# A change to a kernel

A Trainium2 kernel in Tile. Each change is traced through the code before it is run; then its result is given, and at the end why.

## The inputs

From the reference program:

~~~python
kernel_name = 'mk_hybrid_d1_jaxref_r8_591ad9'
~~~

The reference program's inputs, by name, type and shape:

~~~text
L0_attn_a_hidden_states: float32 [8, 512, 128]
L0_attn_a_ln_weight: float32 [128]
L0_attn_a_ln_bias: float32 [128]
L0_attn_a_k_weight: float32 [512, 128]
L0_attn_a_q_weight: float32 [512, 128]
L0_attn_a_bias: float32 [128]
L0_attn_b_w_qkv: float32 [384, 128]
L0_attn_b_w_out: float32 [128, 128]
L0_ffn_gate_w: float32 [128, 8]
L0_ffn_gate_b: float32 [8]
L0_ffn_w1: float32 [8, 128, 512]
L0_ffn_b1: float32 [8, 512]
L0_ffn_w2: float32 [8, 512, 128]
L0_ffn_b2: float32 [8, 128]
L0_ffn_ws1: float32 [128, 512]
L0_ffn_bs1: float32 [512]
L0_ffn_ws2: float32 [512, 128]
L0_ffn_bs2: float32 [128]
~~~

## The kernel

This version passes the check below.

~~~python
import math
from contextlib import ExitStack
import concourse.bass as bass
import concourse.tile as tile
from concourse import mybir
from concourse.masks import make_identity
from concourse._compat import with_exitstack
F32 = mybir.dt.float32
F32R = mybir.dt.float32r
BF16 = mybir.dt.bfloat16
I32 = mybir.dt.int32
AF = mybir.ActivationFunctionType
ALU = mybir.AluOpType
AX = mybir.AxisListType
PSUM = bass.MemoryType.PSUM
SP = mybir.EngineType.SP
PE = mybir.EngineType.PE
ACT = mybir.EngineType.Activation
DVE = mybir.EngineType.DVE
POOL = mybir.EngineType.Pool
P = 128
NB = 8
T = 4
S = P * T
NT = NB * T
TOK = NB * S
I = 512
IC = I // P
E = 8
HID = 512
HC = HID // P
NH = 16
HD = P // NH
RT = 256
NTILE = 2 * TOK // RT + E - 1
REG = TOK + RT
ROWS = E * REG + (E - 1) * RT
CX = P + 2
PR = RT * E // P
YROWS = 2 * TOK + 4 * P * PR
W_2 = HID
B_2 = W_2 + HID
B_1 = B_2 + P
NW = B_1 + HC
S_MAX = 1.0 - 1e-06
LN_EPS = 1e-05
LN2_EPS = 1e-12
THREE = ((0, 0), (0, 1), (1, 0))
@with_exitstack
def model_kernel(
    ctx: ExitStack,
    tc: tile.TileContext,
    hidden: bass.AP,
    ln_w: bass.AP,
    ln_b: bass.AP,
    k_w: bass.AP,
    q_w: bass.AP,
    a_bias: bass.AP,
    w_qkv: bass.AP,
    w_out: bass.AP,
    gate_w: bass.AP,
    gate_b: bass.AP,
    w1: bass.AP,
    b1: bass.AP,
    w2: bass.AP,
    b2: bass.AP,
    ws1: bass.AP,
    bs1: bass.AP,
    ws2: bass.AP,
    bs2: bass.AP,
    out: bass.AP,
):
    nc = tc.nc
    const = ctx.enter_context(tc.tile_pool(name="const", bufs=1))
    work = ctx.enter_context(tc.tile_pool(name="work", bufs=2))
    small = ctx.enter_context(tc.tile_pool(name="small", bufs=3))
    ps_mm = ctx.enter_context(tc.tile_pool(name="ps_mm", bufs=3, space=PSUM))
    ps_y = ctx.enter_context(tc.tile_pool(name="ps_y", bufs=2, space=PSUM))
    ps_tr = ctx.enter_context(tc.tile_pool(name="ps_tr", bufs=2, space=PSUM))
    ps_one = ctx.enter_context(tc.tile_pool(name="ps_one", bufs=1, space=PSUM))
    def fixed(shape, name, dt=F32):
        return const.tile(shape, dt, tag=name, name=name)
    pairs = [fixed([P, 2, T, P], f"x{g}") for g in range(NB // 2)]
    x = [pairs[b // 2][:, b % 2] for b in range(NB)]
    def load_x(b):
        nc.sync.dma_start(out=x[b], in_=hidden[b].rearrange("(p t) d -> p t d", t=T))
    load_x(0)
    kw = fixed([P, IC, P], "kw")
    nc.sync.dma_start(out=kw, in_=k_w.rearrange("(p c) d -> p c d", c=IC))
    load_x(1)
    lnw_bc = fixed([P, P], "lnw_bc")
    nc.sync.dma_start(out=lnw_bc, in_=ln_w.partition_broadcast(P))
    lnb_bc = fixed([P, P], "lnb_bc")
    nc.sync.dma_start(out=lnb_bc, in_=ln_b.partition_broadcast(P))
    bias_bc = fixed([P, P], "bias_bc")
    nc.sync.dma_start(out=bias_bc, in_=a_bias.partition_broadcast(P))
    qw = fixed([P, IC, P], "qw")
    nc.sync.dma_start(out=qw, in_=q_w.rearrange("(p c) d -> p c d", c=IC))
    for b in range(2, NB):
        load_x(b)
    gw_sb = fixed([P, E], "gw_sb")
    nc.sync.dma_start(out=gw_sb, in_=gate_w)
    gb_bc = fixed([P, E], "gb_bc")
    nc.sync.dma_start(out=gb_bc, in_=gate_b.partition_broadcast(P))
    b1_rows = fixed([(E + 1) * HC, P], "b1_rows")
    nc.sync.dma_start(out=b1_rows[: E * HC], in_=b1.rearrange("e (c p) -> (e c) p", p=P))
    nc.sync.dma_start(out=b1_rows[E * HC :], in_=bs1.rearrange("(c p) -> c p", p=P))
    ws1_sb = work.tile([P, HID], F32, tag="xn", name="ws1_sb")
    nc.sync.dma_start(out=ws1_sb, in_=ws1)
    ws2_sb = fixed([P, HC, P], "ws2_sb")
    nc.sync.dma_start(out=ws2_sb, in_=ws2.rearrange("(c p) d -> p c d", p=P))
    wr = fixed([P, E, NW], "wr")
    nc.sync.dma_start(out=wr[:, :, :W_2], in_=w1.rearrange("e d f -> d e f"))
    for e in range(E):
        nc.sync.dma_start(
            out=wr[:, e, W_2:B_2].rearrange("p (c d) -> p c d", c=HC),
            in_=w2[e].rearrange("(c p) d -> p c d", p=P),
        )
        nc.sync.dma_start(out=wr[:, e, B_2:B_1], in_=b2[e].partition_broadcast(P))
    bs2_bc = fixed([P, P], "bs2_bc")
    nc.sync.dma_start(out=bs2_bc, in_=bs2.partition_broadcast(P))
    wqkv_rows = fixed([P, 3, P], "wqkv_rows")
    nc.sync.dma_start(out=wqkv_rows, in_=w_qkv.rearrange("(j p) d -> p j d", p=P))
    wout_rows = fixed([P, P], "wout_rows")
    nc.sync.dma_start(out=wout_rows, in_=w_out)
    ident = fixed([P, P], "ident")
    make_identity(nc, ident)
    def constant(value, name, n=1):
        t = fixed([P, n], name)
        nc.gpsimd.memset(t, value)
        return t
    one = constant(1.0, "one")
    half = constant(-0.5, "half", 2 * T)
    zero = constant(0.0, "zero")
    scrap = fixed([P, 1], "scrap")
    alpha = (2.0 / math.pi) ** 1.125
    sq_bias = constant(alpha * math.pi / 4.0, "sq_bias")
    def within(t, first, last):
        for base, channel, pattern in (first, last):
            nc.gpsimd.affine_select(
                out=t, in_=t, compare_op=ALU.is_ge, fill=0.0, base=base,
                pattern=pattern, channel_multiplier=channel,
            )
    def numbers(shape, pattern, name, base=0, channel=0):
        t = fixed(shape, name)
        nc.gpsimd.iota(
            t, pattern=pattern, base=base, channel_multiplier=channel,
            allow_small_or_imprecise_dtypes=True,
        )
        return t
    before = fixed([P, P], "before", BF16)
    nc.gpsimd.memset(before, 1.0)
    nc.gpsimd.affine_select(
        out=before, in_=before, compare_op=ALU.is_ge, fill=0.0, base=-1,
        pattern=[[1, P]], channel_multiplier=-1,
    )
    ones = fixed([P, P], "ones", BF16)
    nc.gpsimd.memset(ones, 1.0)
    rank = numbers([P, E], [[-1, E]], "rank", base=E)
    expert = numbers([P, E], [[1, E]], "expert")
    region = numbers([P, E], [[REG, E]], "region")
    limits = numbers([P, TOK // RT], [[RT, TOK // RT]], "limits")
    tiles = numbers([P, NTILE], [[1, NTILE]], "tiles")
    tile_row = numbers([P, NTILE], [[RT, NTILE]], "tile_row")
    token2 = numbers([P, NB, T], [[2 * S, NB], [2, T]], "token2", channel=2 * T)
    upto = fixed([P, E, E], "upto")
    nc.gpsimd.memset(upto, 1.0)
    nc.gpsimd.affine_select(
        out=upto, in_=upto, compare_op=ALU.is_ge, fill=0.0, base=0,
        pattern=[[1, E], [-1, E]], channel_multiplier=0,
    )
    mask = fixed([P, NH, HD], "mask")
    nc.gpsimd.memset(mask, 1.0)
    within(mask, (0, 1, [[-HD, NH], [0, HD]]), (HD - 1, -1, [[HD, NH], [0, HD]]))
    own = fixed([P, E], "own")
    nc.gpsimd.memset(own, 1.0)
    within(own, (0, 1, [[-P // E, E]]), (P // E - 1, -1, [[P // E, E]]))
    row0 = numbers([P, 1], [[0, 1]], "row0", channel=PR)
    shift = fixed([P, E], "shift")
    nc.vector.tensor_scalar(shift, expert, float(REG - RT), None, op0=ALU.mult)
    nc.vector.tensor_mul(shift, shift, own)
    pad0 = fixed([P, 1], "pad0")
    nc.vector.tensor_reduce(pad0, shift, AX.X, ALU.add)
    nc.vector.tensor_add(pad0, pad0, row0)
    pad = fixed([P, PR, CX], "pad")
    nc.gpsimd.memset(pad, 0.0)
    to2 = numbers([P, PR], [[2, PR]], "to2", base=2 * (TOK + P * PR), channel=2 * PR)
    nc.vector.tensor_copy(pad[:, :, P], to2)
    xs = [nc.dram_tensor(f"xs{i}", [ROWS, CX], F32).ap() for i in range(2)]
    ys = [nc.dram_tensor(f"ys{i}", [YROWS, P], F32).ap() for i in range(2)]
    for i in range(2):
        nc.sync.dma_start(
            out=xs[i][E * REG :].rearrange("(p r) c -> p r c", r=PR),
            in_=pad[: (E - 1) * RT // PR],
        )
    nc.vector.tensor_scalar_add(pad[:, :, P], to2, float(-2 * P * PR))
    def transposes(sources, name):
        n = sources[0].shape[0]
        pt = ps_tr.tile([P, S], F32, tag="tr", name=f"tr_{name}")
        for j, src in enumerate(sources):
            nc.tensor.transpose(pt[:, j * P : j * P + n], src, ident[:n, :n])
        return pt[:, : (len(sources) - 1) * P + n]
    def parts(dst, src):
        nc.scalar.copy(dst[:, 0], src)
        nc.vector.tensor_sub(dst[:, 1], src, dst[:, 0].bitcast(F32))
    def inverse_root(r, src, floor=None):
        if floor is not None:
            nc.vector.tensor_scalar_max(r, src, floor)
            src = r
        nc.gpsimd.tensor_tensor(r, src, half[:, : r.shape[-1]], op=ALU.pow)
    def column(what, name, n=T):
        return small.tile([P, n], F32, tag=f"{what}{n}", name=f"{what}_{name}")
    def stats(srcs, name):
        n = len(srcs)
        st = small.tile([P, n, 6], F32, tag=f"bnst{n}", name=f"st_{name}")
        mv = small.tile([P, n, 2], F32, tag=f"mv{n}", name=f"mv_{name}")
        for i, src in enumerate(srcs):
            nc.vector.bn_stats(st[:, i], src)
        for i in range(n):
            nc.vector.bn_aggr(mv[:, i], st[:, i])
        return mv
    def inverse_std(mv, name):
        r = column("rstd", name, mv.shape[1])
        nc.vector.tensor_scalar_add(r, mv[:, :, 1], LN_EPS)
        inverse_root(r, r)
        return r
    def normalise(engine, dsts, srcs, mv, r):
        for i, (dst, src) in enumerate(zip(dsts, srcs)):
            engine.tensor_scalar(
                dst, src, mv[:, i, 0:1], r[:, i : i + 1], op0=ALU.subtract, op1=ALU.mult
            )
    def tokens(t, blocks):
        return [t[:, j, i] for j in range(len(blocks)) for i in range(T)]
    kT = fixed([P, IC, P], "kT")
    def keys():
        ksq = spool.tile([P, IC, P], F32, tag="sq", name="ksq", bufs=1)
        nc.scalar.activation(ksq, kw, AF.Square)
        kss = column("ss", "k")
        nc.vector.tensor_reduce(kss, ksq, AX.X, ALU.add)
        rk = column("rn", "k")
        inverse_root(rk, kss, 1e-24)
        yield
        for c in range(IC):
            nc.vector.tensor_scalar_mul(kw[:, c], kw[:, c], rk[:, c : c + 1])
        nc.vector.tensor_copy(
            kT.rearrange("p c i -> p (c i)"), transposes([kw[:, c] for c in range(IC)], "k")
        )
        yield
    def queries(g):
        n = 2 * T
        wide = [P, 2, T, P]
        name = f"q{g}"
        q = spool.tile(wide, F32, tag="q", name=f"q_{g}", bufs=2)
        nc.vector.tensor_sub(q, pairs[g], pairs[g][:, :, :, 0:1].to_broadcast(wide))
        rows = tokens(q, range(2))
        mv = stats(rows, name)
        r = column("rstd", name, n)
        nc.vector.tensor_scalar(
            r, mv[:, :, 1], LN2_EPS, LN2_EPS * LN_EPS, op0=ALU.mult, op1=ALU.add
        )
        nc.vector.tensor_add(r, r, mv[:, :, 1])
        inverse_root(r, r)
        nc.vector.tensor_add(
            pairs[g], pairs[g], bias_bc[:, None, None, :].to_broadcast(wide)
        )
        yield
        normalise(nc.gpsimd, rows, rows, mv, r)
        nc.gpsimd.tensor_mul(q, q, lnw_bc[:, None, None, :].to_broadcast(wide))
        nc.gpsimd.tensor_add(q, q, lnb_bc[:, None, None, :].to_broadcast(wide))
        yield
        sq = spool.tile([P, P], F32, tag="sq1", name=f"sqq_{g}", bufs=1)
        ss = column("ss", name, n)
        for i, row in enumerate(rows):
            nc.vector.scalar_tensor_tensor(
                sq, in0=row, scalar=1.0, in1=row, op0=ALU.mult, op1=ALU.mult,
                accum_out=ss[:, i : i + 1],
            )
        rq = column("rn", name, n)
        inverse_root(rq, ss, 1e-24)
        yield
        nc.vector.tensor_mul(
            q.rearrange("p j t d -> p (j t) d"), q.rearrange("p j t d -> p (j t) d"),
            rq[:, :, None].to_broadcast([P, n, P]),
        )
        qT = spool.tile([P, 2, S], F32, tag="qT", name=f"qT_{g}", bufs=1)
        for j in range(2):
            nc.scalar.copy(qT[:, j], transposes(rows[j * T : (j + 1) * T], f"q{g}_{j}"))
        yield
        for j in range(2):
            b = 2 * g + j
            us[b] = spool.tile([P, IC, S], F32, tag="u", name=f"u_{b}", bufs=3)
            for c in range(IC):
                s_ps = ps_mm.tile([P, S], F32, tag="mm", name=f"s_{b}_{c}")
                nc.tensor.matmul(s_ps, lhsT=kT[:, c], rhs=qT[:, j], start=True, stop=True)
                nc.vector.tensor_scalar(
                    us[b][:, c], s_ps, -S_MAX, S_MAX, op0=ALU.max, op1=ALU.min
                )
            yield
    us = {}
    def logs(b):
        v = spool.tile([P, IC, S], F32, tag="v", name=f"v_{b}", bufs=2)
        nc.scalar.activation(v, us[b], AF.Ln, bias=one, scale=1.0)
        nc.scalar.activation(us[b], us[b], AF.Ln, bias=one, scale=-1.0)
        return v
    def log_ratio(b, v):
        nc.vector.tensor_sub(us[b], v, us[b])
    def angle(b):
        nc.scalar.activation(us[b], us[b], AF.Tanh, scale=0.25)
        nc.scalar.activation(us[b], us[b], AF.Arctan)
    def power(b, v, i):
        if i == 0:
            nc.scalar.activation(v, us[b], AF.Square, bias=sq_bias, scale=alpha)
        elif i < 3:
            nc.scalar.activation(v, v, AF.Square)
        else:
            nc.vector.scalar_tensor_tensor(
                v, in0=us[b], scalar=math.pi / 4.0, in1=v, op0=ALU.add, op1=ALU.mult
            )
    def mixed(b, v):
        x_ps = ps_y.tile([P, T, P], F32, tag="y", name=f"xps_{b}")
        for t in range(T):
            for c in range(IC):
                nc.tensor.matmul(
                    x_ps[:, t], lhsT=v[:, c, t * P : (t + 1) * P], rhs=qw[:, c],
                    start=(c == 0), stop=(c == IC - 1),
                )
        yield
        sq = spool.tile([P, T, P], F32, tag="sq", name=f"sqx_{b}", bufs=1)
        nc.scalar.activation(sq, x_ps, AF.Square)
        yield
        ss = column("ss", f"x{b}")
        nc.vector.tensor_reduce(ss, sq, AX.X, ALU.add)
        rx = column("rn", f"x{b}")
        inverse_root(rx, ss, 1e-24)
        yield
        for t in range(T):
            nc.vector.scalar_tensor_tensor(
                x[b][:, t], in0=x_ps[:, t], scalar=rx[:, t : t + 1], in1=x[b][:, t],
                op0=ALU.mult, op1=ALU.add,
            )
        yield
    b1T = fixed([P, (E + 1) * HC], "b1T")
    wqkvT = fixed([P, 3, P], "wqkvT")
    woutT = fixed([P, P], "woutT")
    gw_hl = fixed([P, 2, E], "gw_hl", F32R)
    ws1_hl = fixed([P, 2, HID], "ws1_hl", F32R)
    def lay_out():
        parts(gw_hl, gw_sb)
        parts(ws1_hl, ws1_sb)
        nc.vector.tensor_copy(b1T, transposes([b1_rows], "b1"))
        nc.vector.tensor_copy(
            wr[:, :, B_1:], b1T[:, : E * HC].rearrange("p (e c) -> p e c", c=HC)
        )
        nc.gpsimd.tensor_add(
            wr[:, :, B_2:B_1], wr[:, :, B_2:B_1], bs2_bc[:, None, :].to_broadcast([P, E, P])
        )
        nc.scalar.copy(
            wqkvT.rearrange("p j d -> p (j d)"),
            transposes([wqkv_rows[:, j] for j in range(3)], "wqkv"),
        )
        nc.vector.tensor_copy(woutT, transposes([wout_rows], "wout"))
    mid = ctx.enter_context(tc.tile_pool(name="mid", bufs=2))
    tops = fixed([P, 2, NT], "tops")
    probs = fixed([P, 2, NT], "probs")
    count = fixed([P, E], "count", BF16)
    x_hl = {}
    def scatter(group, dst, rows, src):
        i = nc.gpsimd.indirect_dma_start(
            out=dst[:], out_offset=bass.IndirectOffsetOnAxis(ap=rows, axis=0),
            in_=src, in_offset=None,
        ).ins
        tc.declare_no_dep(i, group=group, reason="each row is written once")
        tc.add_to_no_dep_group(group, i)
    def dispatch(layer, g):
        name = f"{layer}_{g}"
        n = 2 * T
        if g == 0:
            nc.vector.memset(count, 0.0)
        srcs = tokens(pairs[g], range(2))
        mv = stats(srcs, name)
        r = inverse_std(mv, name)
        yield
        xn = mid.tile([P, n, CX], F32, tag="xn", name=f"xn_{name}", bufs=2)
        dsts = [xn[:, i, :P] for i in range(n)]
        normalise(nc.gpsimd, dsts, srcs, mv, r)
        nc.gpsimd.tensor_scalar(
            xn[:, :, P], token2[:, 2 * g : 2 * g + 2].rearrange("p j t -> p (j t)"),
            1.0, None, op0=ALU.mult,
        )
        yield
        for j in range(2):
            b = 2 * g + j
            x_hl[b] = mid.tile([P, 2, S], F32R, tag="hl", name=f"hl_{layer}_{b}", bufs=4)
            parts(x_hl[b], transposes(dsts[j * T : (j + 1) * T], f"{layer}_{b}"))
            yield
        full = [P, n, E]
        ps = ps_one.tile([P, 3, n * E], F32, tag="one", name=f"one_{name}")
        lg_ps = ps[:, :2].rearrange("p a n -> p (a n)").rearrange("p (t n) -> p t n", t=n)
        for t in range(n):
            for i in range(2):
                nc.tensor.matmul(
                    lg_ps[:, t],
                    lhsT=x_hl[2 * g + t // T][:, i, t % T * P : (t % T + 1) * P],
                    rhs=gw_hl.rearrange("p a e -> p (a e)"), start=(i == 0), stop=(i == 1),
                )
        yield
        lg = small.tile(full, F32, tag="lg", name=f"lg_{name}")
        nc.vector.tensor_add(lg, lg_ps[:, :, :E], gb_bc[:, None, :].to_broadcast(full))
        nc.vector.tensor_add(lg, lg, lg_ps[:, :, E:])
        oh = small.tile([P, 2, n, E], F32, tag="oh", name=f"oh_{name}")
        def first_largest(k):
            top = tops[:, k, g * n : (g + 1) * n]
            nc.vector.tensor_reduce(top, lg, AX.X, ALU.max)
            nc.vector.tensor_tensor(
                oh[:, k], lg, top[:, :, None].to_broadcast(full), ALU.is_equal
            )
            nc.vector.tensor_mul(oh[:, k], oh[:, k], rank[:, None, :].to_broadcast(full))
            best = column("best", f"{name}_{k}", n)
            nc.vector.tensor_reduce(best, oh[:, k], AX.X, ALU.max)
            nc.vector.tensor_tensor(
                oh[:, k], oh[:, k], best[:, :, None].to_broadcast(full), ALU.is_equal
            )
        first_largest(0)
        nc.vector.scalar_tensor_tensor(
            lg, in0=oh[:, 0], scalar=-3e38, in1=lg, op0=ALU.mult, op1=ALU.add
        )
        first_largest(1)
        both = small.tile(full, BF16, tag="both", name=f"both_{name}")
        nc.vector.tensor_add(both, oh[:, 0], oh[:, 1])
        pre = small.tile(full, BF16, tag="pre", name=f"pre_{name}")
        nc.vector.tensor_copy(pre[:, 0], count)
        for t in range(n - 1):
            nc.vector.tensor_add(pre[:, t + 1], pre[:, t], both[:, t])
        nc.vector.tensor_add(count, pre[:, n - 1], both[:, n - 1])
        place = ps[:, 2]
        nc.tensor.matmul(
            place, lhsT=before, rhs=both.rearrange("p t e -> p (t e)"), start=True, stop=False
        )
        nc.tensor.matmul(
            place, lhsT=ones, rhs=pre.rearrange("p t e -> p (t e)"), start=False, stop=True
        )
        first = small.tile(full, F32, tag="first", name=f"first_{name}")
        nc.vector.tensor_mul(first, oh[:, 0], expert[:, None, :].to_broadcast(full))
        nc.vector.tensor_reduce(xn[:, :, P + 1], first, AX.X, ALU.add)
        yield
        row = small.tile(full, F32, tag="row", name=f"row_{name}")
        nc.vector.tensor_add(
            row, place.rearrange("p (t e) -> p t e", t=n),
            region[:, None, :].to_broadcast(full),
        )
        sel = small.tile([P, 2, n, E], F32, tag="sel", name=f"sel_{name}")
        nc.vector.tensor_mul(sel, oh, row[:, None].to_broadcast([P, 2, n, E]))
        rows = small.tile([P, 2, n], I32, tag="rows", name=f"rows_{name}")
        with nc.allow_low_precision(reason="whole numbers, one of them not zero"):
            nc.vector.tensor_reduce(rows, sel, AX.X, ALU.add)
        yield
        for t in range(n):
            for k in range(2):
                scatter(f"to_experts{layer}", xs[layer], rows[:, k, t : t + 1], xn[:, t])
        yield
    def shared(layer, b):
        name = f"{layer}_{b}"
        hl = x_hl[b]
        hT = mid.tile([P, HC, S], F32, tag="hTs", name=f"hTs_{name}")
        for c in range(HC):
            h_ps = ps_mm.tile([P, S], F32, tag="mm", name=f"hs_{name}_{c}")
            for n, (i, j) in enumerate(THREE):
                nc.tensor.matmul(
                    h_ps, lhsT=ws1_hl[:, i, c * P : (c + 1) * P], rhs=hl[:, j],
                    start=(n == 0), stop=(n == 2),
                )
            i = E * HC + c
            nc.scalar.activation(hT[:, c], h_ps, AF.Gelu, bias=b1T[:, i : i + 1])
            yield
        y_ps = ps_y.tile([P, T, P], F32, tag="y", name=f"ysh_{name}")
        for t in range(T):
            for c in range(HC):
                nc.tensor.matmul(
                    y_ps[:, t], lhsT=hT[:, c, t * P : (t + 1) * P], rhs=ws2_sb[:, c],
                    start=(c == 0), stop=(c == HC - 1),
                )
            if t % 2:
                yield
        nc.vector.tensor_add(x[b], y_ps, x[b])
        yield
    def table(layer):
        def fresh(shape, what, dt=F32):
            return small.tile(shape, dt, tag=what, name=f"{what}_{layer}", bufs=1)
        c_ps = ps_one.tile([P, E], F32, tag="one", name=f"c_{layer}")
        nc.tensor.matmul(c_ps, lhsT=ones, rhs=count, start=True, stop=True)
        cnt = fresh([P, E], "cnt")
        nc.vector.tensor_copy(cnt, c_ps)
        pads = fresh([P, E], "pads")
        nc.vector.tensor_mul(pads, cnt, own)
        pad1 = fresh([P, 1], "pad1")
        nc.vector.tensor_reduce(pad1, pads, AX.X, ALU.add)
        pad_row = fresh([P, 1], "pad_row", I32)
        nc.vector.tensor_add(pad_row, pad1, pad0)
        scatter(f"to_experts{layer}", xs[layer], pad_row, pad.rearrange("p r c -> p (r c)"))
        M = TOK // RT
        over = fresh([P, E, M], "over")
        nc.vector.tensor_tensor(
            over, cnt[:, :, None].to_broadcast([P, E, M]),
            limits[:, None, :].to_broadcast([P, E, M]), ALU.is_gt,
        )
        nt = fresh([P, E], "nt")
        nc.vector.tensor_reduce(nt, over, AX.X, ALU.add)
        ends = fresh([P, E, E], "ends")
        nc.vector.tensor_mul(ends, upto, nt[:, None, :].to_broadcast([P, E, E]))
        end = fresh([P, E], "end")
        nc.vector.tensor_reduce(end, ends, AX.X, ALU.add)
        full = [P, NTILE, E]
        past = fresh(full, "past")
        nc.vector.tensor_tensor(
            past, tiles[:, :, None].to_broadcast(full), end[:, None, :].to_broadcast(full),
            ALU.is_ge,
        )
        of = fresh([P, NTILE], "of")
        nc.vector.tensor_reduce(of, past, AX.X, ALU.add)
        nc.vector.tensor_mul(past, past, nt[:, None, :].to_broadcast(full))
        begin = fresh([P, NTILE], "begin")
        nc.vector.tensor_reduce(begin, past, AX.X, ALU.add)
        where = fresh([P, 2, NTILE], "where", I32)
        nc.vector.tensor_scalar_min(where[:, 0], of, float(E - 1))
        r = fresh([P, NTILE], "r")
        nc.vector.scalar_tensor_tensor(
            r, in0=of, scalar=float(REG), in1=tile_row, op0=ALU.mult, op1=ALU.add
        )
        nc.vector.scalar_tensor_tensor(
            where[:, 1], in0=begin, scalar=float(-RT), in1=r, op0=ALU.mult, op1=ALU.add
        )
        return of, where
    def routed(layer, of, where, ring):
        def fetch(i):
            why = "computed on the chip, in range for any counts"
            r = nc.values_load(
                where[0:1, 1, i : i + 1], engines=[SP], min_val=0, max_val=ROWS - RT,
                skip_runtime_bounds_check_because=why,
            )
            e = nc.values_load(
                where[0:1, 0, i : i + 1], engines=[SP], min_val=0, max_val=E - 1,
                skip_runtime_bounds_check_because=why,
            )
            xt = ring.tile([P, 2, CX], F32, tag="xt", name=f"xt_{layer}_{i}", bufs=5)
            nc.sync.dma_start(
                out=xt, in_=xs[layer][bass.ds(r, RT)].rearrange("(p j) c -> p j c", j=2)
            )
            ws = ring.tile([P, NW], F32, tag="ws", name=f"ws_{layer}_{i}", bufs=5)
            nc.sync.dma_start(out=ws, in_=wr[:, bass.ds(e, 1)].rearrange("p a n -> p (a n)"))
            return xt, ws
        def output_part(i, j, xt, ws, hT, y_ps, y):
            for c in range(HC):
                nc.tensor.matmul(
                    y_ps[:, j], lhsT=hT[:, c, j * P : (j + 1) * P],
                    rhs=ws[:, W_2 + c * P : W_2 + (c + 1) * P],
                    start=(c == 0), stop=(c == HC - 1),
                )
        def send(i, j, ws, y_ps, y, to):
            nc.vector.tensor_add(y[:, j], y_ps[:, j], ws[:, B_2:B_1])
            scatter(f"to_tokens{layer}", ys[layer], to[:, j : j + 1], y[:, j])
        def hidden_part(i, m, w_hl, hl):
            h_ps = ps_mm.tile([P, 2, RT], F32, tag="mm", name=f"h_{layer}_{i}_{m}")
            for q in range(2):
                c = 2 * m + q
                for n, (a, v) in enumerate(THREE):
                    nc.tensor.matmul(
                        h_ps[:, q], lhsT=w_hl[:, a, c * P : (c + 1) * P], rhs=hl[:, v],
                        start=(n == 0), stop=(n == 2),
                    )
            return h_ps
        def gelu(i, m, h_ps, ws, hT):
            for q in range(2):
                c = 2 * m + q
                nc.scalar.activation(hT[:, c], h_ps[:, q], AF.Gelu, bias=ws[:, B_1 + c : B_1 + c + 1])
        AHEAD = 3
        fetched = {i: fetch(i) for i in range(AHEAD)}
        w_hl, t_hl, hT = {}, {}, {}
        def split(i):
            w_hl[i] = ring.tile([P, 2, HID], F32R, tag="w_hl", name=f"w_hl_{layer}_{i}")
            parts(w_hl[i], fetched[i][1][:, :W_2])
        def turned(i):
            xt = fetched[i][0]
            return transposes([xt[:, j, :P] for j in range(2)], f"t{layer}_{i}")
        def turn(i, pt):
            t_hl[i] = ring.tile([P, 2, RT], F32R, tag="t_hl", name=f"t_hl_{layer}_{i}")
            parts(t_hl[i], pt)
        with tc.manual_schedule(engines={PE, ACT, DVE}):
            turn(0, turned(0))
            split(0)
            for i in range(NTILE + 1):
                p = i - 1
                if i + AHEAD < NTILE:
                    fetched[i + AHEAD] = fetch(i + AHEAD)
                if i < NTILE:
                    hT[i] = ring.tile([P, HC, RT], F32, tag="hT", name=f"hT_{layer}_{i}")
                    h0 = hidden_part(i, 0, w_hl[i], t_hl[i])
                if i + 1 < NTILE:
                    pt = turned(i + 1)
                if p >= 0:
                    xt, ws = fetched[p]
                    y_ps = ps_y.tile([P, 2, P], F32, tag="y", name=f"y_{layer}_{p}")
                    y = ring.tile([P, 2, P], F32, tag="yo", name=f"yo_{layer}_{p}", bufs=3)
                    to = ring.tile([P, 2], I32, tag="to", name=f"to_{layer}_{p}", bufs=3)
                    output_part(p, 0, xt, ws, hT[p], y_ps, y)
                if i < NTILE:
                    h1 = hidden_part(i, 1, w_hl[i], t_hl[i])
                if p >= 0:
                    output_part(p, 1, xt, ws, hT[p], y_ps, y)
                if i < NTILE:
                    gelu(i, 0, h0, fetched[i][1], hT[i])
                if p >= 0:
                    nc.vector.scalar_tensor_tensor(
                        to, in0=xt[:, :, P + 1], scalar=of[:, p : p + 1], in1=xt[:, :, P],
                        op0=ALU.not_equal, op1=ALU.add,
                    )
                if i + 1 < NTILE:
                    turn(i + 1, pt)
                    split(i + 1)
                if p >= 0:
                    send(p, 0, ws, y_ps, y, to)
                if i < NTILE:
                    gelu(i, 1, h1, fetched[i][1], hT[i])
                if p >= 0:
                    send(p, 1, ws, y_ps, y, to)
    def softmax():
        nc.vector.tensor_sub(probs[:, 1], tops[:, 1], tops[:, 0])
        nc.scalar.activation(probs[:, 1], probs[:, 1], AF.Exp)
        nc.vector.tensor_scalar_add(probs[:, 0], probs[:, 1], 1.0)
        nc.vector.reciprocal(probs[:, 0], probs[:, 0])
        nc.vector.tensor_mul(probs[:, 1], probs[:, 1], probs[:, 0])
    def fetch_y(layer, b, pool):
        y = pool.tile([P, T, 2, P], F32, tag="y2", name=f"y2_{layer}_{b}", bufs=3)
        nc.sync.dma_start(
            out=y,
            in_=ys[layer][2 * S * b : 2 * S * (b + 1)].rearrange(
                "(p t k) d -> p t k d", t=T, k=2
            ),
        )
        return y
    def combine(layer, b, y):
        for t in range(T):
            i = b * T + t
            for k in range(2):
                nc.vector.scalar_tensor_tensor(
                    x[b][:, t], in0=y[:, t, k], scalar=probs[:, k, i : i + 1], in1=x[b][:, t],
                    op0=ALU.mult, op1=ALU.add,
                )
    mask2 = mask.rearrange("p h e -> p (h e)")
    def feature_map(pool, dst, src, name):
        shape = list(src.shape)
        e = pool.tile(shape, F32, tag=f"e{name[0]}", name=f"e_{name}")
        nc.scalar.activation(e, src, AF.Exp)
        r = pool.tile(shape, F32, tag=f"r{name[0]}", name=f"r_{name}")
        nc.scalar.activation(r, src, AF.Relu)
        nc.vector.scalar_tensor_tensor(
            dst, in0=e, scalar=1.0, in1=r, op0=ALU.min, op1=ALU.add
        )
    def linear_attention(b, pool):
        srcs = [x[b][:, t] for t in range(T)]
        mv = stats(srcs, f"c{b}")
        r = inverse_std(mv, f"c{b}")
        yield
        xn = pool.tile([P, T, P], F32, tag="xn3", name=f"xn3_{b}")
        dsts = [xn[:, t] for t in range(T)]
        normalise(nc.gpsimd, dsts, srcs, mv, r)
        yield
        xnT = pool.tile([P, S], F32, tag="xnT", name=f"xnT_{b}")
        nc.scalar.copy(xnT, transposes(dsts, f"c{b}"))
        yield
        q_ps = ps_mm.tile([P, S], F32, tag="mm", name=f"q_ps_{b}")
        nc.tensor.matmul(q_ps, lhsT=wqkvT[:, 0], rhs=xnT, start=True, stop=True)
        qf = pool.tile([P, S], F32, tag="qf", name=f"qf_{b}")
        feature_map(pool, qf, q_ps, f"q_{b}")
        yield
        kf = pool.tile([P, T, P], F32, tag="kf", name=f"kf_{b}")
        vv = pool.tile([P, T, P + 1], F32, tag="vv", name=f"vv_{b}")
        nc.gpsimd.memset(vv[:, :, P : P + 1], 1.0)
        for m in range(T // 2):
            kv_ps = ps_mm.tile([P, 2, 2 * P], F32, tag="mm", name=f"kv_ps_{b}_{m}")
            for r in range(2):
                t = 2 * m + r
                nc.tensor.matmul(
                    kv_ps[:, r], lhsT=xnT[:, t * P : (t + 1) * P],
                    rhs=wqkvT[:, 1:3].rearrange("p j d -> p (j d)"), start=True, stop=True,
                )
            feature_map(pool, kf[:, 2 * m : 2 * m + 2], kv_ps[:, :, :P], f"k_{b}_{m}")
            nc.scalar.copy(vv[:, 2 * m : 2 * m + 2, :P], kv_ps[:, :, P:])
            yield
        m_ps = ps_one.tile([P, P + 1], F32, tag="one", name=f"m_ps_{b}")
        for t in range(T):
            nc.tensor.matmul(
                m_ps, lhsT=kf[:, t], rhs=vv[:, t], start=(t == 0), stop=(t == T - 1)
            )
        kvx = pool.tile([P, P + NH], F32, tag="kvx", name=f"kvx_{b}")
        nc.vector.tensor_mul(kvx[:, :P], m_ps[:, :P], mask2)
        ksum = small.tile([P, 1], F32, tag="ksum", name=f"ksum_{b}")
        nc.vector.tensor_copy(ksum, m_ps[:, P : P + 1])
        nc.vector.tensor_scalar_mul(kvx[:, P:], mask[:, :, 0], ksum)
        yield
        ao = pool.tile([P, T, P], F32, tag="ao", name=f"ao_{b}")
        for m in range(T // 2):
            n_ps = ps_y.tile([P, 2, 2 * P], F32, tag="y", name=f"n_ps_{b}_{m}")
            for r in range(2):
                t = 2 * m + r
                nc.tensor.matmul(
                    n_ps[:, r, : P + NH], lhsT=qf[:, t * P : (t + 1) * P], rhs=kvx,
                    start=True, stop=True,
                )
            den = small.tile([P, 2, NH], F32, tag="den", name=f"den_{b}_{m}")
            nc.vector.tensor_scalar_max(den, n_ps[:, :, P : P + NH], 1e-06)
            nc.vector.reciprocal(den, den)
            for r in range(2):
                nc.vector.tensor_mul(
                    ao[:, 2 * m + r].rearrange("p (h e) -> p h e", e=HD),
                    n_ps[:, r, :P].rearrange("p (h e) -> p h e", e=HD),
                    den[:, r, :, None].to_broadcast([P, NH, HD]),
                )
        yield
        aoT = pool.tile([P, S], F32, tag="aoT", name=f"aoT_{b}")
        nc.scalar.copy(aoT, transposes([ao[:, t] for t in range(T)], f"ao_{b}"))
        yield
        y_ps = ps_y.tile([P, T, P], F32, tag="y", name=f"yc_{b}")
        for t in range(T):
            nc.tensor.matmul(
                y_ps[:, t], lhsT=aoT[:, t * P : (t + 1) * P], rhs=woutT, start=True, stop=True
            )
        nc.vector.tensor_add(x[b], y_ps, x[b])
        yield
    def step(gen, n=1):
        for _ in range(n):
            next(gen, None)
    G = NB // 2
    with tc.tile_pool(name="spool", bufs=3) as spool, tc.manual_schedule(engines={PE, ACT, DVE}):
        k, q = keys(), queries(0)
        step(q)
        step(k)
        step(q)
        step(k)
        step(q, 4)
        lay_out()
        d, sh = None, []
        for g in range(G):
            a, b = 2 * g, 2 * g + 1
            va = logs(a)
            if d:
                step(d, 4)
            log_ratio(a, va)
            vb = logs(b)
            if d:
                step(d, 2)
            for s in sh:
                step(s, 2)
            log_ratio(b, vb)
            nc.scalar.activation(scrap, zero, AF.Arctan)
            angle(a)
            q = queries(g + 1) if g + 1 < G else iter(())
            step(q)
            power(a, va, 0)
            power(a, va, 1)
            power(a, va, 2)
            step(q)
            if d:
                step(d)
            power(a, va, 3)
            ma, mb = mixed(a, va), mixed(b, vb)
            step(ma)
            angle(b)
            step(q)
            power(b, vb, 0)
            step(ma)
            power(b, vb, 1)
            step(q)
            power(b, vb, 2)
            step(ma)
            step(q, 2)
            step(ma)
            power(b, vb, 3)
            step(mb)
            sh = [shared(0, 2 * g - 2), shared(0, 2 * g - 1)] if g else []
            for s in sh:
                step(s, 4)
            for s in sh:
                step(s)
            step(mb, 3)
            for s in sh:
                step(s)
            if d:
                step(d)
            d = dispatch(0, g)
            step(d)
        step(d, 8)
        for s in sh:
            step(s, 2)
        where = table(0)
        for b in range(NB - 2, NB):
            s = shared(0, b)
            step(s, 8)
    with tc.tile_pool(name="ring0", bufs=2) as ring:
        routed(0, *where, ring)
    with tc.tile_pool(name="apool", bufs=2) as apool, tc.manual_schedule(engines={PE, ACT, DVE}):
        softmax()
        ys2 = [fetch_y(0, b, apool) for b in range(2)]
        la = []
        for b in range(2):
            combine(0, b, ys2[b])
            la.append(linear_attention(b, apool))
            step(la[b], 3)
        d, sh = iter(()), [iter(())] * 2
        for g in range(G):
            A, B = la
            step(A, 3)
            step(d)
            step(B, 3)
            for s in sh:
                step(s, 3)
            step(A)
            step(d, 2)
            step(B)
            step(d)
            step(A)
            sh = [shared(1, b) for b in (2 * g - 4, 2 * g - 3)] if g >= 2 else [iter(())] * 2
            step(d)
            step(B)
            step(sh[0], 2)
            step(d)
            step(A)
            step(sh[0], 2)
            step(B)
            if g + 1 < G:
                ys2 = [fetch_y(0, b, apool) for b in (2 * g + 2, 2 * g + 3)]
            step(A)
            step(B)
            step(sh[1], 2)
            if g + 1 < G:
                for j in range(2):
                    b = 2 * g + 2 + j
                    combine(0, b, ys2[j])
                    la[j] = linear_attention(b, apool)
                    step(la[j])
                for j in range(2):
                    step(la[j], 2)
            step(sh[1], 2)
            step(d)
            d = dispatch(1, g)
            step(d)
        for s in sh:
            step(s, 4)
        step(d, 8)
        where = table(1)
        for b in range(NB - 4, NB):
            s = shared(1, b)
            step(s, 8)
    with tc.tile_pool(name="ring1", bufs=2) as ring:
        routed(1, *where, ring)
    with tc.tile_pool(name="opool", bufs=2) as opool:
        softmax()
        for b in range(NB):
            combine(1, b, fetch_y(1, b, opool))
            nc.sync.dma_start(out=out[b].rearrange("(p t) d -> p t d", t=T), in_=x[b])
_INS = [
    "L0_attn_a_hidden_states",
    "L0_attn_a_ln_weight",
    "L0_attn_a_ln_bias",
    "L0_attn_a_k_weight",
    "L0_attn_a_q_weight",
    "L0_attn_a_bias",
    "L0_attn_b_w_qkv",
    "L0_attn_b_w_out",
    "L0_ffn_gate_w",
    "L0_ffn_gate_b",
    "L0_ffn_w1",
    "L0_ffn_b1",
    "L0_ffn_w2",
    "L0_ffn_b2",
    "L0_ffn_ws1",
    "L0_ffn_bs1",
    "L0_ffn_ws2",
    "L0_ffn_bs2",
]
_OUTS = [((8, 512, 128), "float32")]
def kernel(**inputs):
    import numpy as _np
    import concourse.bacc as _bacc
    import concourse.tile as _tile
    from concourse import mybir as _mybir
    from concourse.bass_utils import run_bass_kernel_spmd as _run
    nc = _bacc.Bacc("TRN2", target_bir_lowering=False, num_devices=1)
    arrays, args = {}, []
    for name in _INS:
        a = _np.ascontiguousarray(inputs[name])
        arrays[f"in_{name}_dram"] = a
        args.append(
            nc.dram_tensor(
                f"in_{name}_dram", a.shape, _mybir.dt.from_np(a.dtype), kind="ExternalInput"
            ).ap()
        )
    for i, (shape, dtype) in enumerate(_OUTS):
        dt = _mybir.dt.from_np(_np.dtype(dtype))
        args.append(nc.dram_tensor(f"out_{i}_dram", shape, dt, kind="ExternalOutput").ap())
    with _tile.TileContext(nc) as tc:
        model_kernel(tc, *args)
    r = _run(nc, [arrays], core_ids=[0])
    return r.results[0]["out_0_dram"]
~~~

## The check

Each version is built for the chip and then run in the instruction-level simulator with its race detector on. The run must end, and the outputs must be finite and agree with the reference within bounds. A version can fail by a data race, a semaphore race, a deadlock, NaN or inf, wrong values, a read of memory that it has not written, or a refusal by the build. The simulator fills memory that was never written with NaN and refuses most reads of bytes that still belong to an earlier tile. Tile gives a tile its slot at its first write; tiles of one tag take their slots in the order in which the code first writes them, while other ready work may be reordered; a deadlock over slots is found when the kernel is built.

## Change 1, to the kernel above

~~~diff
--- before.py
+++ after.py
@@ -158,7 +158,12 @@
     nc.gpsimd.memset(ones, 1.0)
     rank = numbers([P, E], [[-1, E]], "rank", base=E)
     expert = numbers([P, E], [[1, E]], "expert")
-    region = numbers([P, E], [[REG, E]], "region")
+    region = fixed([P, E], "region", BF16)
+    nc.gpsimd.memset(region, 0.0)
+    nc.gpsimd.iota(
+        region[:1], pattern=[[REG, E]], base=0, channel_multiplier=0,
+        allow_small_or_imprecise_dtypes=True,
+    )
     limits = numbers([P, TOK // RT], [[RT, TOK // RT]], "limits")
     tiles = numbers([P, NTILE], [[1, NTILE]], "tiles")
     tile_row = numbers([P, NTILE], [[RT, NTILE]], "tile_row")
@@ -260,11 +265,8 @@
         )
         nc.vector.tensor_add(r, r, mv[:, :, 1])
         inverse_root(r, r)
-        nc.vector.tensor_add(
-            pairs[g], pairs[g], bias_bc[:, None, None, :].to_broadcast(wide)
-        )
-        yield
-        normalise(nc.gpsimd, rows, rows, mv, r)
+        yield
+        normalise(nc.vector, rows, rows, mv, r)
         nc.gpsimd.tensor_mul(q, q, lnw_bc[:, None, None, :].to_broadcast(wide))
         nc.gpsimd.tensor_add(q, q, lnb_bc[:, None, None, :].to_broadcast(wide))
         yield
@@ -277,6 +279,9 @@
             )
         rq = column("rn", name, n)
         inverse_root(rq, ss, 1e-24)
+        nc.gpsimd.tensor_add(
+            pairs[g], pairs[g], bias_bc[:, None, None, :].to_broadcast(wide)
+        )
         yield
         nc.vector.tensor_mul(
             q.rearrange("p j t d -> p (j t) d"), q.rearrange("p j t d -> p (j t) d"),
@@ -382,7 +387,7 @@
         yield
         xn = mid.tile([P, n, CX], F32, tag="xn", name=f"xn_{name}", bufs=2)
         dsts = [xn[:, i, :P] for i in range(n)]
-        normalise(nc.gpsimd, dsts, srcs, mv, r)
+        normalise(nc.vector, dsts, srcs, mv, r)
         nc.gpsimd.tensor_scalar(
             xn[:, :, P], token2[:, 2 * g : 2 * g + 2].rearrange("p j t -> p (j t)"),
             1.0, None, op0=ALU.mult,
@@ -394,19 +399,19 @@
             parts(x_hl[b], transposes(dsts[j * T : (j + 1) * T], f"{layer}_{b}"))
             yield
         full = [P, n, E]
-        ps = ps_one.tile([P, 3, n * E], F32, tag="one", name=f"one_{name}")
-        lg_ps = ps[:, :2].rearrange("p a n -> p (a n)").rearrange("p (t n) -> p t n", t=n)
+        flat = "p t e -> p (t e)"
+        ps = ps_one.tile([P, 2, n, E], F32, tag="one", name=f"one_{name}")
+        lg_ps, place = ps[:, 0], ps[:, 1]
         for t in range(n):
-            for i in range(2):
+            hl = x_hl[2 * g + t // T]
+            for i, (a, v) in enumerate(THREE):
                 nc.tensor.matmul(
-                    lg_ps[:, t],
-                    lhsT=x_hl[2 * g + t // T][:, i, t % T * P : (t % T + 1) * P],
-                    rhs=gw_hl.rearrange("p a e -> p (a e)"), start=(i == 0), stop=(i == 1),
+                    lg_ps[:, t], lhsT=hl[:, v, t % T * P : (t % T + 1) * P], rhs=gw_hl[:, a],
+                    start=(i == 0), stop=(i == 2),
                 )
         yield
         lg = small.tile(full, F32, tag="lg", name=f"lg_{name}")
-        nc.vector.tensor_add(lg, lg_ps[:, :, :E], gb_bc[:, None, :].to_broadcast(full))
-        nc.vector.tensor_add(lg, lg, lg_ps[:, :, E:])
+        nc.vector.tensor_add(lg, lg_ps, gb_bc[:, None, :].to_broadcast(full))
         oh = small.tile([P, 2, n, E], F32, tag="oh", name=f"oh_{name}")
         def first_largest(k):
             top = tops[:, k, g * n : (g + 1) * n]
@@ -420,36 +425,36 @@
             nc.vector.tensor_tensor(
                 oh[:, k], oh[:, k], best[:, :, None].to_broadcast(full), ALU.is_equal
             )
-        first_largest(0)
+            return best
+        best = first_largest(0)
         nc.vector.scalar_tensor_tensor(
             lg, in0=oh[:, 0], scalar=-3e38, in1=lg, op0=ALU.mult, op1=ALU.add
         )
         first_largest(1)
         both = small.tile(full, BF16, tag="both", name=f"both_{name}")
         nc.vector.tensor_add(both, oh[:, 0], oh[:, 1])
-        pre = small.tile(full, BF16, tag="pre", name=f"pre_{name}")
-        nc.vector.tensor_copy(pre[:, 0], count)
-        for t in range(n - 1):
-            nc.vector.tensor_add(pre[:, t + 1], pre[:, t], both[:, t])
-        nc.vector.tensor_add(count, pre[:, n - 1], both[:, n - 1])
-        place = ps[:, 2]
+        nc.vector.tensor_scalar(
+            xn[:, :, P + 1], best, -1.0, float(E), op0=ALU.mult, op1=ALU.add
+        )
+        yield
         nc.tensor.matmul(
-            place, lhsT=before, rhs=both.rearrange("p t e -> p (t e)"), start=True, stop=False
-        )
-        nc.tensor.matmul(
-            place, lhsT=ones, rhs=pre.rearrange("p t e -> p (t e)"), start=False, stop=True
-        )
-        first = small.tile(full, F32, tag="first", name=f"first_{name}")
-        nc.vector.tensor_mul(first, oh[:, 0], expert[:, None, :].to_broadcast(full))
-        nc.vector.tensor_reduce(xn[:, :, P + 1], first, AX.X, ALU.add)
-        yield
-        row = small.tile(full, F32, tag="row", name=f"row_{name}")
-        nc.vector.tensor_add(
-            row, place.rearrange("p (t e) -> p t e", t=n),
-            region[:, None, :].to_broadcast(full),
-        )
+            place.rearrange(flat), lhsT=before, rhs=both.rearrange(flat), start=True, stop=False
+        )
+        for t in range(1, n):
+            nc.tensor.matmul(
+                place[:, t:].rearrange(flat), lhsT=ones, rhs=both[:, : n - t].rearrange(flat),
+                start=False, stop=False,
+            )
+        for last, t in ((False, region), (True, count)):
+            nc.tensor.matmul(
+                place, lhsT=ones, rhs=t[:, None, :].to_broadcast(full), start=False, stop=last
+            )
+        added = small.tile([P, E], F32, tag="added", name=f"added_{name}")
+        nc.vector.tensor_reduce(added, both.rearrange("p t e -> p e t"), AX.X, ALU.add)
+        nc.vector.tensor_add(count, count, added)
+        yield
         sel = small.tile([P, 2, n, E], F32, tag="sel", name=f"sel_{name}")
-        nc.vector.tensor_mul(sel, oh, row[:, None].to_broadcast([P, 2, n, E]))
+        nc.vector.tensor_mul(sel, oh, place[:, None].to_broadcast([P, 2, n, E]))
         rows = small.tile([P, 2, n], I32, tag="rows", name=f"rows_{name}")
         with nc.allow_low_precision(reason="whole numbers, one of them not zero"):
             nc.vector.tensor_reduce(rows, sel, AX.X, ALU.add)
@@ -662,7 +667,7 @@
         yield
         xn = pool.tile([P, T, P], F32, tag="xn3", name=f"xn3_{b}")
         dsts = [xn[:, t] for t in range(T)]
-        normalise(nc.gpsimd, dsts, srcs, mv, r)
+        normalise(nc.vector, dsts, srcs, mv, r)
         yield
         xnT = pool.tile([P, S], F32, tag="xnT", name=f"xnT_{b}")
         nc.scalar.copy(xnT, transposes(dsts, f"c{b}"))
~~~

### Trace

1. The diff in order.
 - `region` becomes a BF16 tile: a memset to 0, then an iota into partition 0 only.
 - `queries`: the bias add moves from segment 1 (DVE) to the end of segment 3 (GpSimd). `normalise` moves to DVE. The yield count is unchanged.
 - `dispatch`: `normalise` moves to DVE.
 - `dispatch`: `ps` becomes `[P, 2, n, E]`, tag "one". The logits use three matmuls per `t` from `THREE`.
 - `dispatch`: `first_largest` returns `best`, and `xn[:, :, P + 1]` is made from `best`. `pre`, `first` and `row` go.
 - `dispatch`: `place` is built by 1 + 7 + 2 matmuls, `added` is new, and the yields are rearranged.
 - `linear_attention`: `normalise` moves to DVE.

2. `region` values. REG = 4096 + 256 = 4352 = 17·256. For e = 7 the value is 30464 = 119·256, and 119 needs seven significant bits, so BF16 holds every entry exactly. The memset writes all 128 partitions before the iota rewrites `region[:1]`. Both are Pool instructions, and partition 0 belongs to the same core in each. A `ones` matmul over it sums 127 zeros and one row, so each output partition gets e·4352. Exact.

3. `queries`. Does the moved bias add change what q reads? `tensor_sub(q, pairs[g], ...)` is in segment 1, and the add onto `pairs[g]` is in segment 3, later in program order. The first other reader or writer of `x[b]` is the last segment of `mixed(b)`, for the same g. For g + 1 the query generator finishes inside trip g, while `mixed` of g + 1 starts in trip g + 1. `dispatch(0, g)` follows `mixed`. The add is therefore in place before its readers, and Tile orders GpSimd against DVE. All operands are SBUF, which GpSimd may use. Closed.

4. PSUM layout. `ps` holds 2·8·8·4 = 512 bytes per partition, inside one 2 KiB bank. The logits are eight groups, each opened and closed before the next, so a start that clears the bank's bits harms no open sum. The `place` group begins with `start=True` over all 64 columns. The Trainium skill's PSUM page says later matmuls without first_mm add where the bit is set. Shifts t = 1..7 write `place[:, t:]`, all inside those columns. Nothing else writes the bank before release, because the tag has one slot. Closed.

5. `place` values. Shift t adds `both[:, j]` into `place[:, t + j]`. Column 0 gets none; column 3 gets both 2, 1, 0; column 7 gets both 6..0. Adding `before`·both, region and count gives the old `row`. `count` is read by the matmul and then updated by `nc.vector.tensor_add(count, count, added)`, later in program order. Per-partition counts are at most 32, exact in BF16. `sel` now takes one PSUM input, `place`, and one SBUF input, `oh`, on DVE, which is legal.

6. `xn[:, :, P + 1]`. `rank` is 8 − e, `best` is the rank of the first maximum, and −best + 8 = e. This equals the old sum of `oh[:, 0] * expert`. The `best` tile of k = 0 survives one more allocation of tag "best8" with three slots. Logits: hi·hi, lo·hi and hi·lo are kept; the dropped lo·lo term is tiny. Closed.

7. Segments of `dispatch`. Old:
 - 1 stats, 2 xn, 3 and 4 hl, 5 logits, 6 selection and place, 7 rows, 8 scatter.

 New:
 - 1 to 5 the same, 6 selection (`yield` after the `xn[:, :, P + 1]` write), 7 place and count (`yield`), 8 sel and rows (`yield`), 9 scatter (`yield`).

 The generator has one segment more. Do all callers step it nine times?

8. Layer 0 calls. `d = dispatch(0, g)` then `step(d)` is 1. In the next trip `step(d, 4)` makes 5, `step(d, 2)` makes 7, the one before `power(a, va, 3)` makes 8, and the one before rebinding makes 9. For g = 3: 1 plus `step(d, 8)` = 9. All scatters of layer 0 run, and `table(0)` sees the complete `count`. Closed.

9. Layer 1 calls. After creation, `step(d)` is 1. In the next trip:
 - after `step(A, 3)`: 2
 - `step(d, 2)`: 4
 - after `step(B)`: 5
 - after `sh = ...`: 6
 - after `step(sh[0], 2)`: 7
 - after the last `step(sh[1], 2)`: 8

 Then `d = dispatch(1, g)` rebinds the name. Eight calls end at the yield after `rows`; segment 9 never runs. The old generator's eighth segment was its scatter, so eight calls sufficed before. No hunk touches this loop.

10. Per trip: dispatch(1, 0) is dropped in trip 1, dispatch(1, 1) in trip 2 and dispatch(1, 2) in trip 3. Only dispatch(1, 3) gets 1 + 8 = 9. So `scatter("to_experts1", xs[1], ...)` is issued for blocks 6 and 7 only. Segment 7 did run for all four, so `count` counts all 4096 tokens, 8192 assignments, and blocks 6 and 7 are placed after the earlier counts.

11. What `routed(1)` reads. For each expert with tokens in blocks 0 to 5, rows from e·4352 up to that sum receive no data. Writers of `xs[1]` are the tail fill at `E * REG`, the pads after each expert's count, and the token scatters. Layer 0 wrote `xs[0]`, another tensor. Tile 0 of a used expert fetches `xs[1][bass.ds(r, RT)]` at its region base, so it loads rows never written. The simulator has NaN there, in rows meant for the transposes, the gelu and `to`, the int32 scatter index taken from `xt[:, :, P]`. `ys[1]` also lacks rows for those tokens.

12. The `linear_attention` hunk only moves engines on SBUF operands, with no segment change. Space is not in question: `pre`, `first` and `row` go, and `added` is 32 bytes per slot.

13. Weighing. The new arithmetic holds and layer 0 is intact. The missing ninth step in layer 1 is fixed in program order and occurs on every schedule. The first consequence is the layer 1 fetch of never-written rows of `xs[1]`. The forecast is a read of unwritten memory, with NaN as the nearest other label.

Verdict before the run: it reads memory that it has not written, or goes out of bounds (chance of passing: 3 in 100).

### Result

The version produced NaN or inf.

~~~text
NonfiniteError: xs1 has 33280 nan elements, 100%
~~~

## Trying a fix

Steps 9 and 10 found it: layer 1 advances dispatches 0 to 2 only eight times. The message's `xs1` is `xs[1]`, and 33280 = RT·CX = 256·130, one whole fetched tile, 100% NaN. The loop needs one more `step(d)` before rebinding.

~~~diff
--- before.py
+++ after.py
@@ -846,5 +846,5 @@
                     step(la[j], 2)
             step(sh[1], 2)
-            step(d)
+            step(d, 2)
             d = dispatch(1, g)
             step(d)
~~~

Dispatches 0 to 2 of layer 1 now get nine calls, so their scatters are issued; dispatch 3 already has 1 + 8. The risk is tag "one", with one slot: `ps` is first written in segment 5, after B's `m_ps`, and last read in segment 8, before the next trip's `m_ps`, so PE cannot wait on itself. Layer 0 steps stay at nine. A numerical fault hidden in layer 1 is the remaining doubt. Chance of passing: 92 in 100.

The patched version passed the check.

The run confirms that the ninth call lets layer 1 finish with values in bounds, though the patched version was not run on a chip. The patch cures the fault, because the missing scatters are now issued. It gives up no part of the change. The extra `step(d)` could also stand earlier in the trip, but only after the `step(B)` that emits B's `m_ps`. Placed before it, the call would move segment 5 ahead of that `m_ps`, and `ps` would hold the one slot of tag "one" while PE still has the `place` matmuls of segment 7 behind `m_ps`. No run tested another placement.

## Why change 1 failed

The deciding rule comes from the code: a Python generator emits only the segments it is stepped through. In the passing kernel `dispatch` had eight segments, which the eight calls of the layer 1 loop met exactly, and layer 0 had a call to spare. The NaN fill is the check's. A chip would be harmed too: six blocks' tokens never reach the experts, and stale DRAM is used as data and as scatter indices. Not run on a chip.

The trace in hindsight. The forecast had the failure and its mechanism right, but not the reported label: the verdict said a read of unwritten memory, while the result was NaN or inf, which step 13 named as the nearest other label. Steps 7 to 9 decided it and hold, and steps 10 and 11 follow the fault to the fetch of unwritten `xs[1]` rows. The first result did not by itself settle the arithmetic checks of steps 2, 5 and 6. The patched version keeps that arithmetic, the iota into `region[:1]` included, and passed, which supports them for these inputs. The trace named no second fault, and the run showed none.

To carry over. When a change adds or moves a `yield` in a generator stepped by hand, recount its segments against the calls at every call site before the name is rebound, since one loop may have a spare call and another none. Check which segment holds the writes that others read.
